# A change to a kernel

A Trainium2 kernel in raw Bass. Each change is traced through the code before it is run; then its result is given, and at the end why.

## The inputs

From the reference program:

~~~python
kernel_name = 'mk_prb_d2_jaxref_r4_50a30c'
~~~

The reference program's inputs, by name, type and shape:

~~~text
L0_attn_x: float32 [1, 4096, 256]
L0_attn_w_qkv: float32 [768, 256]
L0_attn_w_out: float32 [256, 256]
L0_attn_b_out: float32 [256]
L0_attn_proj: float32 [8, 32, 128]
L0_ffn_weight: float32 [256, 256]
L0_ffn_bias: float32 [256]
L1_attn_Wq: float32 [256, 256]
L1_attn_bq: float32 [256]
L1_attn_Wk: float32 [256, 256]
L1_attn_bk: float32 [256]
L1_attn_Wv: float32 [256, 256]
L1_attn_bv: float32 [256]
L1_attn_Wo: float32 [256, 256]
L1_attn_bo: float32 [256]
L1_attn_W1: float32 [256, 1024]
L1_attn_b1: float32 [1024]
L1_attn_W2: float32 [1024, 256]
L1_attn_b2: float32 [256]
L1_attn_g1: float32 [256]
L1_attn_beta1: float32 [256]
L1_attn_g2: float32 [256]
L1_attn_beta2: float32 [256]
L1_ffn_Wfc_s: float32 [256, 1024]
L1_ffn_bfc_s: float32 [1024]
L1_ffn_Wproj_s: float32 [1024, 256]
L1_ffn_bproj_s: float32 [256]
L1_ffn_Wr: float32 [256, 8]
L1_ffn_Wfc: float32 [8, 256, 1024]
L1_ffn_bfc: float32 [8, 1024]
L1_ffn_Wproj: float32 [8, 1024, 256]
L1_ffn_bproj: float32 [8, 256]
~~~

## The kernel

This version passes the check below. Parts that the changes do not touch are left out, as marked.

~~~python
from contextlib import ExitStack
import concourse.bass as bass
from concourse import mybir
f32 = mybir.dt.float32
bf16 = mybir.dt.bfloat16
u32 = mybir.dt.uint32
ALU = mybir.AluOpType
ACT = mybir.ActivationFunctionType
AX = mybir.AxisListType
P = 128
N_TOK = 4096
D = 256
DC = D // P
BLK = 512
NB = N_TOK // BLK
TPB = BLK // P
# ... lines 17 to 22 left out
HG = 4
NG = H1 // HG
PARTS = 3
Q_PART = (0, 0, 1, 1, 0, 2)
K_PART = (0, 1, 0, 1, 2, 0)
ROWS = HD1 * len(Q_PART)
KT = N_TOK // P
KB = N_TOK // BLK
HID = 1024
HC = HID // P
NE = 8
NT = N_TOK // P
# ... lines 35 to 42 stand in the diff
class Chain:
    def __init__(self, eng, sem):
        self.eng, self.sem, self.base, self.n = eng, sem, 0, 0
    def step(self, ins):
        self.n += 1
        ins.then_inc(self.sem, 1)
        self.eng.wait_ge(self.sem, self.base + self.n)
    def mark(self, ins):
        self.n += 1
        ins.then_inc(self.sem, 1)
def wait_alone(eng, sem, value, spare):
    eng.wait_ge(sem, value)
    eng.sem_inc(spare, 1)
# ... lines 56 to 65 left out
def front(nc, io, scr, LG, early):
    with ExitStack() as ctx:
        def sb(name, shape, dt=f32):
            return ctx.enter_context(nc.sbuf_tensor("f_" + name, shape, dt))
        S = semaphores(nc, ctx, "f", "x_load x2_load tab_load wq_load pj_load wr_load w_load ident_ok consts pchain zero_ok "
                 "p_fill p_drain x_fill x_drain f_fill f_drain w_fill w_drain b_fill b_drain g_fill g_drain c_fill c_drain "
                 "wd_fill wd_drain chain0 chain1 chain2 chainf chainw rstd0_in rstd0_out rstd1_in rstd1_out rstd2_out pool1 "
                 "xn_ready xd_ready feat xb_ready den_ready xn1_ready z_ready rot_ready hi_ready r1_ready mid_ready lo_ready "
                 "wq_ready turned bias_ok store_t store_p store_v store_r store_x store_z spare")
# ... lines 75 to 136 left out
        ROUNDS = NB + 3
# ... lines 138 to 143 left out
        def _(sp):
# ... lines 145 to 164 left out
            def shared_rows(i):
                n = SHARED[i]
                sp.wait_ge(S["store_t"], 16 * (n + 1))
                sp.dma_start(early["xT"][i], scr["xn1T"][:, n * BLK:(n + 1) * BLK].rearrange(
                    "(c p) n -> p c n", p=P)).then_inc(early["load"], 16)
            def shared_early():
                sp.wait_ge(S["xd_ready"], NB)
                sp.wait_ge(S["p_fill"], NB * NP_)
                sp.dma_start(early["wfs"], io["Wfc_s"].rearrange("(c p) n -> p c n", p=P)).then_inc(early["load"], 16)
                sp.dma_start(early["wps"], io["Wproj_s"].rearrange("(c p) n -> p c n", p=P)).then_inc(early["load"], 16)
                sp.dma_start(early["bias"][:], io["bfc_s"]).then_inc(early["load"], 16)
                shared_rows(0)
                shared_rows(1)
            for it in range(ROUNDS):
# ... lines 179 to 187 left out
                if it == 1:
                    sp.wait_ge(S["zero_ok"], 1)
                    sp.dma_start(scr["xs"].rearrange("(a p) c -> p a c", p=P),
                                 zero[:].unsqueeze(1).to_broadcast([P, SLOTS // P, D])).then_inc(S["store_z"], 16)
# ... lines 192 to 225 left out
        def _(pool):
# ... lines 227 to 250 left out
            for it in range(ROUNDS):
                p, a, b, d = blocks(it)
                if b is not None:
# ... lines 254 to 263 left out
                    G_.tensor_tensor(mr1[:], mr1[:], minus4[:], ALU.mult).then_inc(S["rstd2_out"], 1)
                    G_.tensor_tensor(rstd2[:], ve2[:], mhalf[:], ALU.pow).then_inc(S["rstd2_out"], 1)
                if d is not None:
                    if p is not None:
                        pool.wait_ge(S["xd_ready"], p + 1)
                    for m in range(4):
                        pool.wait_ge(S["hi_ready"], d * 4 + m + 1)
                        G_.tensor_tensor(rc[:, m, :], rc[:, m, :], parts[:, 0, m, :], ALU.subtract).then_inc(S["r1_ready"], 1)
                    for m in range(4):
                        pool.wait_ge(S["mid_ready"], d * 4 + m + 1)
                        G_.tensor_tensor(parts[:, 2, m, :], rc[:, m, :], parts[:, 1, m, :], ALU.subtract).then_inc(S["lo_ready"], 1)
                if a is not None:
                    if it == 1:
                        pool.wait_ge(S["w_load"], 16 * LOADS_W)
                        G_.tensor_tensor(bias0[:, 0, :], bias0[:, 0, :], bias0[:, 1, :], ALU.add).then_inc(S["bias_ok"], 1)
# ... lines 279 to 287 left out
        def _(act):
# ... lines 289 to 358 left out
        def _(dve):
# ... lines 360 to 380 left out
                wait_alone(dve, c.sem, c.base + c.n, S["spare"])
# ... lines 382 to 439 left out
            def turn(d, m):
                dve.wait_ge(S["c_fill"], d * NC + m + 1)
                if m == 0:
                    dve.wait_ge(S["tab_load"], 16 * (d + 1))
                    at_least(dve, S["lo_ready"], d * 4)
                n, odd = m // 2, m % 2
                bank = G[:, m % 2, :]
                to = rs if odd else rc
                V.scalar_tensor_tensor(to[:, 2 * n, :], bank, bqk[:, m:m + 1], tab[:, odd, :], ALU.add, ALU.mult).then_inc(S["turned"], 1)
                V.scalar_tensor_tensor(to[:, 2 * n + 1, :], bank, bqk[:, m:m + 1], tab[:, 1 - odd, :],
                                       ALU.add, ALU.mult).then_inc(S["c_drain"], 1)
            def rotate(d, n):
                dve.wait_ge(S["turned"], d * 4 + 2 * n + 2)
                dve.wait_ge(S["c_drain"], d * NC + 2 * n + 2)
                for m in (2 * n, 2 * n + 1):
                    V.tensor_tensor(rc[:, m, :], rc[:, m, :], rs[:, m, :],
                                    ALU.add if m % 2 else ALU.subtract).then_inc(S["rot_ready"], 1)
            def values(d, u):
# ... lines 458 to 460 left out
                V.tensor_tensor(va[:, 2 * u:2 * u + 2, :, 0:HD1],
                                G[:, u, :].rearrange("p (t h e) -> p t h e", t=2, e=HD1),
                                bvb[:].rearrange("p (h e) -> p h e", e=HD1).unsqueeze(1).to_broadcast([P, 2, H1, HD1]),
                                ALU.add).then_inc(S["c_drain"], 1)
# ... lines 465 to 504 left out
        def _(pe):
            T = nc.tensor
# ... lines 507 to 657 left out
def layouts(a):
# ... lines 659 to 661 left out
    halves = lambda w: c(np.concatenate([w[..., 0::2], w[..., 1::2]], -1))
    bq, bk = a["L1_attn_bq"], a["L1_attn_bk"]
    b4 = np.stack([bq[0::2], bq[1::2], bk[0::2], bk[1::2]], 1)
    freq = (1.0 / np.float32(10000.0) ** (np.arange(0, HD1, 2, dtype=np.float32) / np.float32(HD1))).astype(np.float32)
    ang = np.arange(N_TOK, dtype=np.float32)[None, :] * freq[:, None]
    pair = np.arange(P) % (HD1 // 2)
    rope = np.stack([np.cos(ang)[pair], np.sin(ang)[pair]], 1).astype(np.float32)
    return {
        "x": c(a["L0_attn_x"].reshape(N_TOK, D)),
        "wqkvT": c(a["L0_attn_w_qkv"].T), "woutT": c(a["L0_attn_w_out"].T),
        "proj": a["L0_attn_proj"], "b_out": a["L0_attn_b_out"],
        "ffn_w": a["L0_ffn_weight"], "ffn_bias": a["L0_ffn_bias"],
        "Wq": halves(a["L1_attn_Wq"]), "Wk": halves(a["L1_attn_Wk"]),
        "Wv": a["L1_attn_Wv"], "bv": a["L1_attn_bv"], "bqk": c(b4),
# ... lines 676 to 682 stand in the diff
        "Wfc_s": a["L1_ffn_Wfc_s"], "bfc_s": col(a["L1_ffn_bfc_s"]),
        "Wproj_s": a["L1_ffn_Wproj_s"], "bproj_s": a["L1_ffn_bproj_s"],
        "Wfc": a["L1_ffn_Wfc"], "bfc": c(a["L1_ffn_bfc"].reshape(NE, HC, P).transpose(2, 0, 1)),
        "Wproj": a["L1_ffn_Wproj"], "bproj": a["L1_ffn_bproj"],
    }
def scratch(nc):
    def dram(name, shape, dt=f32):
        return nc.dram_tensor("scr_" + name, shape, dt).ap()
    return {
        "resid": dram("resid", (N_TOK, D)), "xn1": dram("xn1", (N_TOK, D)), "xn1T": dram("xn1T", (D, N_TOK)),
        "xs": dram("xs", (SLOTS, D)), "ys": dram("ys", (SLOTS, D)), "va": dram("va", (N_TOK, H1 * 2 * HD1)),
        "qparts": dram("qparts", (PARTS, D, N_TOK), bf16), "kparts": dram("kparts", (PARTS, D, N_TOK), bf16),
        "att": dram("att", (NG, P, N_TOK)),
# ... lines 696 to 700 left out
SIDES = HG // 2
CHUNKS = HG * KT
# ... lines 703 to 709 left out
PERIOD = len(SCORE_BANKS)
# ... lines 711 to 714 left out
SHR = 4
SHALF = BLK // 2
HALVES = 2 * len(SHARED)
STEPS = HC * HALVES
SHARED_SORT, SHARED_LOAD = 6, 13
SHARED_TURN = SHARED_LOAD + PAIRS // 2
TURN_PERIOD = 14
EVENTS = SIDES * PAIRS
# ... lines 723 to 730 stand in the diff
    return HALF * side + HD1 * (r % LEADING)
def piece(r):
    return r // LEADING
def shift_row(side):
    return HALF * side + HD1 * (len(Q_PART) - LEADING)
# ... lines 736 to 739 left out
def attention(nc, io, scr, LG, share, slot, owner, pre, early):
    with ExitStack() as ctx:
        def sb(name, shape, dt=f32):
            return ctx.enter_context(nc.sbuf_tensor("a_" + name, shape, dt))
        def pb(name, shape, dt=f32):
            return ctx.enter_context(nc.psum_tensor("a_" + name, shape, dt))
        S = semaphores(nc, ctx, "a", "first load0 load1 ones_ok ident_ok pchain chain qk_done exp_done av_done o_copied "
# ... lines 747 to 749 left out
        load = (S["load0"], S["load1"])
        LOADS = SIDES * (NB + 1) * len(Q_PART) + 1
# ... lines 752 to 774 left out
        hT = scratch1[:, 0:SHR * SHALF].rearrange("p (r n) -> p r n", r=SHR)
# ... lines 776 to 783 left out
        def part(*shape):
            size = 1
            for d in shape:
                size *= d
            i = 0
            while ends[i] + size > homes[i][1]:
                i += 1
            v = homes[i][0][:, ends[i]:ends[i] + size]
            ends[i] += size
            return v.rearrange("p (a b) -> p a b", b=shape[1]) if len(shape) == 2 else v
        gt = [part(NT, NE) for _ in range(5)]
        g1s = [part(NT) for _ in range(3)]
        pick = [part(NT, NE) for _ in range(TOPK)]
# ... lines 797 to 805 stand in the diff
        def _(pool):
            nc.gpsimd.memset(tri, 1.0).then_inc(S["tchain"], 1)
            pool.wait_ge(S["tchain"], 1)
            nc.gpsimd.affine_select(out=tri, in_=tri, compare_op=ALU.is_gt, fill=0.0, base=0,
# ... lines 810 to 815 left out
                def step(ins):
                    at[0] += 1
                    ins.then_inc(S["shift"], 1)
                    pool.wait_ge(S["shift"], (n - 1) * SHIFT_STEPS + at[0])
# ... lines 820 to 840 left out
            for i, n in enumerate(SHARED):
                pool.wait_ge(S["sh_y"], 2 * (i + 1))
                nc.gpsimd.dma_start(scr["resid"][n * BLK:(n + 1) * BLK, :].rearrange("(t p) c -> p t c", p=P), YS[i],
                                    accum_op=ALU.add).then_inc(S["sh_store"], 16)
# ... lines 845 to 847 left out
            def scatter(i, n):
                j = i % 2
                pool.wait_ge(row_load[j], (i // 2 + 1) * 16)
                for t in range(TPB):
                    for k in range(TOPK):
                        pool.wait_ge(S["av_done"], (n + 1) * KT + (t * TOPK + k) * 3)
# ... lines 854 to 856 left out
            for n in range(1, NG * NB):
                shifts(n)
                i = n - FIRST_ROWS
                if i == 0:
                    pool.wait_ge(S["slots_ok"], TOPK)
# ... lines 862 to 864 left out
        def _(sp):
# ... lines 866 to 900 left out
            def store_out(n, G, b):
                sp.wait_ge(S["o_copied"], n + 2)
                sp.dma_start(scr["att"][G, :, bass.ds(b * BLK, BLK)], OS[:]).then_inc(S["att_store"], 16)
            def load_rows(i):
                j = i % 2
                if i >= 2:
                    sp.wait_ge(row_store[j], i // 2 * TPB * TOPK * 16)
                sp.dma_start(XR[j][:], scr["xn1"][i * BLK:(i + 1) * BLK, :].rearrange(
                    "(t p) c -> p t c", p=P)).then_inc(row_load[j], 16)
            def rows(n):
                if n == FIRST_ROWS - 1:
                    sp.wait_ge(S["owner_ok"], 1)
# ... lines 913 to 917 left out
            sp.dma_start(flat(num), io["tilenum"].partition_broadcast(P)).then_inc(S["num_load"], 16)
# ... lines 919 to 923 left out
            for G in range(NG):
# ... lines 925 to 928 left out
                    sp.wait_ge(S["av_done"], (n + 1) * KT)
                    load_group(G + 1)
                if G == NG - 1:
                    sp.wait_ge(S["av_done"], (n + 1) * KT)
# ... lines 933 to 939 stand in the diff
                    store_out(n + b - 1, G, b - 1)
                    store_negmax(n + b + 1, G % 2, b + 1)
                    rows(n + b)
                store_out(n + NB - 2, G, NB - 2)
# ... lines 944 to 949 left out
        def _(pe):
            T = nc.tensor
# ... lines 952 to 962 left out
            def negmax_transpose(k, n):
                wait_alone(pe, S["negmax_ready"], n + 1, S["spare"])
                T.transpose(negT_ps(k), negparts[:].rearrange("p s r c -> p (s r c)"), identb[:]).then_inc(S["negmax_turned"], 1)
# ... lines 966 to 981 left out
            def one_block(G, b, next1, next2):
                n, j = G * NB + b, G % 2
                event = first_event(n)
                for k in range(KT // 2):
# ... lines 986 to 989 left out
                    more = PERIOD * (k + 1) < CHUNKS
                    def part(d, p):
                        if d < HG or more:
                            return score(j, b, c + d, p)
                        return score(*next1, d - HG, p)
# ... lines 995 to 1000 left out
                    part(0, 1).then_inc(S["qk_done"], 1)
# ... lines 1002 to 1013 left out
                    part(1, 1).then_inc(S["qk_done"], 2)
# ... lines 1015 to 1024 left out
                    part(3, 1).then_inc(S["qk_done"], 1)
# ... lines 1026 to 1029 left out
                    part(4, 1).then_inc(S["qk_done"], 1)
# ... lines 1031 to 1035 left out
                    part(5, 1).then_inc(S["qk_done"], 1)
# ... lines 1037 to 1045 left out
                    part(7, 1).then_inc(S["qk_done"], 2)
# ... lines 1047 to 1093 left out
            pe.wait_ge(early["load"], 16 * (3 + len(SHARED)))
# ... lines 1095 to 1098 left out
            T.matmul(PS[:, 0, 0:NT * NE], tri, flat(both), start=True, stop=True).then_inc(S["counted"], 1)
            T.matmul(PS[:, 1, 0:NT * NE], ones, flat(both), start=True, stop=True).then_inc(S["counted"], 1)
            for g in range(SHARED_SORT, SHARED_LOAD):
                shared_step(g)
            pe.wait_ge(S["first"], FIRST * 16)
# ... lines 1104 to 1109 left out
            pe.wait_ge(load[0], (LOADS - FIRST) * 16)
# ... lines 1111 to 1125 left out
            for G in range(NG):
# ... lines 1127 to 1129 left out
                if not last:
                    pe.wait_ge(S["ones_ok"], 4 * SIDES)
                    pe.wait_ge(load[1 - j], (LOADS * ((G + 1) // 2 + 1) - (0 if G % 2 == 0 else FIRST)) * 16)
# ... lines 1133 to 1138 left out
        def _(act):
# ... lines 1140 to 1151 left out
            def spread(n, k):
                act.wait_ge(S["negmax_turned"], n + 1)
                if n:
                    act.wait_ge(S["negmax_load"], n * 16 * SIDES)
                nc.scalar.copy(negT[:], negT_ps(k)).then_inc(S["negmaxT_copied"], 1)
# ... lines 1157 to 1174 left out
            def shared_sums(i):
                act.wait_ge(S["sh_down"], HC * (i + 1))
                nc.scalar.copy(YS[i // 2][:, 2 * (i % 2):2 * (i % 2) + 2, :].rearrange("p t c -> p (t c)"),
                               OT[:, 0:2 * D]).then_inc(S["sh_y"], 1)
            act.wait_ge(early["load"], 16 * (3 + len(SHARED)))
# ... lines 1180 to 1192 left out
        def _(dve):
# ... lines 1194 to 1196 left out
            V.tensor_tensor(gt[0], LG[:], bcast(g1s[0], NE), ALU.subtract).then_inc(S["gate_in"], 1)
# ... lines 1198 to 1210 left out
            V.tensor_tensor(both, pick[0], pick[1], ALU.add).then_inc(S["both_ok"], 1)
            r.step(V.tensor_tensor(g1s[0], g1s[1], g1s[2], ALU.add))
            r.step(V.reciprocal(g1s[0], g1s[0]))
            for k in range(TOPK):
                r.step(V.tensor_tensor(share[:, k, :], g1s[1 + k], g1s[0], ALU.mult))
            rank, count = gt[0], gt[1]
            dve.wait_ge(S["counted"], 2)
            r.mark(V.tensor_copy(flat(rank), PS[:, 0, 0:NT * NE]))
            V.tensor_copy(flat(count), PS[:, 1, 0:NT * NE]).then_inc(S["tables_ok"], 1)
            def sorting():
# ... lines 1221 to 1223 left out
                yield
                for k, d in enumerate(ROUTE_STEPS):
                    a, b = run[k % 2], run[1 - k % 2]
                    r.mark(V.tensor_copy(b[:, 0:d, :], a[:, 0:d, :]))
                    r.step(V.tensor_tensor(b[:, d:NT, :], a[:, d:NT, :], a[:, 0:NT - d, :], ALU.add))
# ... lines 1229 to 1257 stand in the diff
                    yield
                    r.step(V.tensor_reduce(slotf, sel, AX.X, ALU.add))
                    yield
# ... lines 1261 to 1273 stand in the diff
                V.tensor_reduce(MX[n % 2][:, :, x], PS[:, bank:bank + SIDES, :], AX.X,
                                ALU.max).then_inc(S["mp_free"], SIDES)
            def maximum(n, e, side, bank, x):
                dve.wait_ge(S["mp_full"], e)
                V.reduce_max(MX[n % 2][:, side, x:x + 1], PS[:, bank, :], AX.X).then_inc(S["mp_free"], 1)
            def shifts_first():
# ... lines 1280 to 1283 left out
                c.step(V.tensor_tensor(sides, sides, negparts[:, :, 0, :], ALU.subtract))
# ... lines 1285 to 1314 left out
def routed_experts(nc, io, scr, owner, tt, pre):
    with ExitStack() as ctx:
        def sb(name, shape, dt=f32):
            return ctx.enter_context(nc.sbuf_tensor("e_" + name, shape, dt))
        S = semaphores(nc, ctx, "e", "turned rows_ready up_done hid_ready "
                 "down_done y_ready store0 store1 store2 spare")
        load = (pre["load0"], pre["load1"], pre["load2"])
        store = (S["store0"], S["store1"], S["store2"])
        ident = pre["ident"]
        WF, WP, BF, BP, XS = pre["WF"], pre["WP"], pre["BF"], pre["BP"], pre["XS"]
        xT = [sb(f"xT{j}", [P, DC, ET]) for j in range(EBUF)]
        hT = [sb(f"hT{j}", [P, HC, ET]) for j in range(EBUF)]
        Y = [sb(f"Y{j}", [P, ESUB, D]) for j in range(EBUF)]
        UPB = 4
        UP = ctx.enter_context(nc.psum_tensor("e_up", [P, UPB, BLK], f32))
        DN = ctx.enter_context(nc.psum_tensor("e_dn", [P, ESUB, BLK], f32))
        TP = ctx.enter_context(nc.psum_tensor("e_tp", [P, BLK], f32))
# ... lines 1332 to 1337 stand in the diff
            def tiles_begun(n):
                pool.wait_ge(S["up_done"], n * HC)
            tail_weights(pool, io, tt, lambda i: tiles_begun(EBUF + 3 * min(i, TAIL_BIG)))
            for i in range(2):
                first_rows(pool, scr, tt, i, lambda k: tiles_begun(TAIL_ROWS + (NTILE - TAIL_ROWS) * (i * TAIL_IN + k) // (2 * TAIL_IN)))
# ... lines 1343 to 1443 stand in the diff
                    attended(dve, V, tt, 0, j)
TAIL_IN = 3 + 2 * NG
TAIL_W = 12
TAIL_BIG = 5
TAIL_ROWS = EBUF + 3 * TAIL_BIG + 1
UPS = 2 * HC
TURN_Z = 6
NEXT_UP = HC + 3
def tail_tiles(nc, ctx, early):
    def sb(name, shape, dt=f32):
        return ctx.enter_context(nc.sbuf_tensor("t_" + name, shape, dt))
# ... lines 1455 to 1470 left out
    tt["xT"] = [sb(f"xT{j}", [P, DC, BLK]) for j in range(2)]
# ... lines 1472 to 1481 left out
def there(tt, name, i):
    if i < 2:
        return tt[f"early{i}"], TAIL_IN * 16
    each = 2 * NG if name == "sum" else 1
    rows = [n for n in range(2 + i % 2, i + 1, 2) if name != "xt" or n not in SHARED]
    return tt[f"{name}{i % 2}"], len(rows) * each * 16
def load_sums(eng, scr, tt, i, G, sem):
# ... lines 1489 to 1492 left out
    eng.dma_start(tt["DEN"][j][rows, k, :], heads[:, HD1:HD1 + 1, n].to_broadcast([HG, HD1, BLK])).then_inc(sem, 16)
def load_block(eng, scr, tt, i, name, src, sem):
    eng.dma_start(tt[name][i % 2][:], scr[src][i * BLK:(i + 1) * BLK, :].rearrange("(t p) c -> p t c", p=P)).then_inc(sem, 16)
def load_turned(eng, scr, tt, i, sem):
    eng.dma_start(tt["xT"][i % 2][:], scr["xn1T"][:, i * BLK:(i + 1) * BLK].rearrange("(c p) n -> p c n", p=P)).then_inc(sem, 16)
# ... lines 1498 to 1507 left out
def attended(dve, V, tt, i, k):
# ... lines 1509 to 1511 left out
    V.tensor_tensor(tt["attT"][:, k, :], tt["SUM"][j][:, k, :], tt["DEN"][j][:, k, :], ALU.mult).then_inc(tt["att_ready"], 1)
def tail(nc, io, scr, slot, share, tt, pre):
    with ExitStack() as ctx:
        def sb(name, shape, dt=f32):
            return ctx.enter_context(nc.sbuf_tensor("u_" + name, shape, dt))
        S = semaphores(nc, ctx, "u", "pchain chain bias_ok a_filled a_drained w_filled w_drained d_filled d_drained "
                 "rstd_in rstd_out z_ready mixed y_load0 y_load1 out_store")
        y_load = (S["y_load0"], S["y_load1"])
        XN1, RES, xT, attT = tt["XN1"], tt["RES"], tt["xT"], tt["attT"]
# ... lines 1521 to 1529 left out
        Y = sb("Y", [P, TPB, D])
        Z = sb("Z", [P, TPB, D])
        zT = sb("zT", [P, DC, BLK])
        HR = 4
        hT = sb("hT", [P, HR, BLK])
# ... lines 1535 to 1540 left out
        DN = ctx.enter_context(nc.psum_tensor("u_d", [P, 2, BLK], f32))
        pairs = lambda bank: bank.rearrange("p (t n) -> p t n", t=2)
# ... lines 1543 to 1554 left out
        def _(sp):
            def put(i):
                sp.wait_ge(S["d_drained"], 2 * (i + 1))
                sp.dma_start(io["out"][i * BLK:(i + 1) * BLK, :].rearrange("(t p) c -> p t c", p=P),
                             OUT[i % 2]).then_inc(S["out_store"], 16)
            for i in range(2, NB):
# ... lines 1561 to 1566 left out
                if i not in SHARED:
                    if i - 2 not in SHARED:
                        sp.wait_ge(S["a_filled"], use_up(i - 2, HC - 1) + 1)
# ... lines 1570 to 1576 left out
        def _(pool):
            nc.gpsimd.memset(mhalf[:], -0.5).then_inc(S["pchain"], 1)
            pool.wait_ge(S["pchain"], 1)
            for i in range(NB):
                if i >= 2:
                    pool.wait_ge(S["mixed"], (i - 1) * TPB)
                for t in range(TPB):
                    for k in range(TOPK):
                        n = i * TPB + t
                        nc.gpsimd.indirect_dma_start(
                            out=YG[i % 2][:, t, k, :], out_offset=None, in_=scr["ys"],
                            in_offset=bass.IndirectOffsetOnAxis(ap=slot[:, k, n:n + 1], axis=0)).then_inc(y_load[i % 2], 16)
# ... lines 1589 to 1591 left out
        def _(pe):
            T = nc.tensor
# ... lines 1594 to 1596 left out
            def turn(src, k, use):
                room(use)
                for t in range(TPB):
                    last = T.transpose(A[:, use % BANKS, t * P:(t + 1) * P], src[:, t, k * P:(k + 1) * P], ident[:])
                last.then_inc(S["a_filled"], 1)
# ... lines 1602 to 1615 left out
            def up(i, u):
                m, half, use = u % HC, u // HC, use_up(i, u)
                room(use)
                if u == 0:
                    pe.wait_ge(*there(tt, "xt", i))
                if u == HC:
                    pe.wait_ge(S["a_drained"], use_z(i, DC - 1) + 1)
                src = zT if half else xT[i % 2]
                for k in range(DC):
                    last = T.matmul(A[:, use % BANKS, :], up_w[half][:, k, m * P:(m + 1) * P], src[:, k, :],
                                    start=k == 0, stop=k == DC - 1)
                last.then_inc(S["a_filled"], 1)
            def down(i, u):
                m, half = u % HC, u // HC
                pe.wait_ge(S["a_drained"], use_up(i, u) + 1)
                for t in range(TPB):
                    if u == first_up(i) and i and t % 2 == 0:
                        pe.wait_ge(S["d_drained"], 2 * (i - 1) + t // 2 + 1)
                    last = T.matmul(DN[:, t // 2, t % 2 * D:(t % 2 + 1) * D], hT[:, u % HR, t * P:(t + 1) * P],
                                    down_w[half][:, m, :], start=u == first_up(i) and t % 2 == 0,
                                    stop=u == UPS - 1 and t % 2 == 1)
                    if u == UPS - 1 and t % 2:
                        last.then_inc(S["d_filled"], 1)
# ... lines 1639 to 1654 left out
        def _(act):
# ... lines 1656 to 1662 left out
            for i in range(NB):
                for u in range(first_up(i), UPS):
# ... lines 1665 to 1668 left out
                    nc.scalar.activation(hT[:, u % HR, :], A[:, use % BANKS, :], ACT.Relu if u >= HC else ACT.Gelu_apprx_tanh,
                                         bias=(tt["b1c"] if u >= HC else tt["bfs"])[:, m:m + 1]).then_inc(S["a_drained"], 1)
        @block.vector
        def _(dve):
# ... lines 1673 to 1675 left out
            def drain(i):
# ... lines 1677 to 1679 left out
                for u in range(2):
                    dve.wait_ge(S["d_filled"], 2 * i + u + 1)
                    V.tensor_tensor(OUT[j][:, 2 * u:2 * u + 2, :], pairs(DN[:, u, :]), RES[j][:, 2 * u:2 * u + 2, :],
                                    ALU.add).then_inc(S["d_drained"], 1)
            dve.wait_ge(tt["w_load"], TAIL_W * 16)
            c.step(V.tensor_tensor(bout[:], tt["b2b"][:], tt["bpb"][:], ALU.add))
            for i in range(NB):
# ... lines 1687 to 1689 left out
                for u in range(2):
                    dve.wait_ge(S["w_filled"], 2 * i + u + 1)
                    V.tensor_tensor(Y[:, 2 * u:2 * u + 2, :], pairs(W[:, u, :]), XN1[j][:, 2 * u:2 * u + 2, :],
                                    ALU.add).then_inc(S["w_drained"], 1)
# ... lines 1694 to 1702 left out
                V.tensor_scalar(ve[:], mv[:, :, 1], EPS, None, ALU.add).then_inc(S["rstd_in"], 1)
                dve.wait_ge(S["rstd_out"], i + 1)
                for t in range(TPB):
                    V.tensor_scalar(Z[:, t, :], Y[:, t, :], mv[:, t, 0:1], rstd[:, t:t + 1],
                                    ALU.subtract, ALU.mult).then_inc(S["z_ready"], 1)
# ... lines 1708 to 1716 left out
                dve.wait_ge(y_load[j], (i // 2 + 1) * TPB * TOPK * 16)
                for k in range(TOPK):
                    for t in range(TPB):
                        ins = V.scalar_tensor_tensor(RES[j][:, t, :], YG[j][:, t, k, :], share[:, k, i * TPB + t:i * TPB + t + 1],
# ... lines 1721 to 1729 left out
def early_memory(nc, ctx):
    early = semaphores(nc, ctx, "h", "load")
    early["K"] = ctx.enter_context(nc.sbuf_tensor("h_K", [P, HG, N_TOK], bf16))
    early["bias"] = ctx.enter_context(nc.sbuf_tensor("h_bias", [P, HC], f32))
    k = early["K"][:].rearrange("p h n -> p (h n)").bitcast(f32)
    end = [0]
    def part(size):
        a = end[0]
        end[0] = a + size
        return k[:, a:a + size]
# ... lines 1740 to 1752 left out
def first_experts(nc, ctx):
    pre = semaphores(nc, ctx, "p", "load0 load1 load2")
    pre["ident"] = ctx.enter_context(nc.sbuf_tensor("p_ident", [P, P], f32))
    pre["K"] = ctx.enter_context(nc.sbuf_tensor("p_K", [P, HG, N_TOK], bf16))
    pre["Q"] = ctx.enter_context(nc.sbuf_tensor("p_Q", [P, NB * HG * BLK], bf16))
    k = pre["K"][:].rearrange("p h n -> p (h n)").bitcast(f32)
    q = pre["Q"][:].bitcast(f32)
    ends = [0, 0]
    def part(mem, i, size):
        a = ends[i]
        ends[i] = a + size
        return mem[:, a:a + size]
    w = DC * HID
    big = [part(k, 0, w) for _ in range(4)] + [part(q, 1, w) for _ in range(2)]
    pre["WF"] = [v.rearrange("p (c n) -> p c n", c=DC) for v in big[0::2]]
    pre["WP"] = [v.rearrange("p (c n) -> p c n", c=HC) for v in big[1::2]]
    pre["XS"] = [part(q, 1, ESUB * D).rearrange("p (t c) -> p t c", t=ESUB) for _ in range(EBUF)]
    pre["BP"] = [part(q, 1, D) for _ in range(EBUF)]
# ... lines 1771 to 1781 stand in the diff
    sp.dma_start(pre["BP"][j], io["bproj"][one, :].rearrange("o n -> (o n)").partition_broadcast(P)).then_inc(load, 16)
def program(nc, io):
    scr = scratch(nc)
    with ExitStack() as ctx:
        share = ctx.enter_context(nc.sbuf_tensor("g_share", [P, TOPK, NT], f32))
        slot = ctx.enter_context(nc.sbuf_tensor("g_slot", [P, TOPK, NT], u32))
        owner = ctx.enter_context(nc.sbuf_tensor("g_owner", [P, NTILE], u32))
        LG = ctx.enter_context(nc.sbuf_tensor("g_logits", [P, NT, NE], f32))
        early = early_memory(nc, ctx)
        front(nc, io, scr, LG, early)
        pre = first_experts(nc, ctx)
        attention(nc, io, scr, LG, share, slot, owner, pre, early)
# ... lines 1794 to 1803 left out
    io = {name: nc.dram_tensor(name, a.shape, mybir.dt.from_np(a.dtype), kind="ExternalInput").ap()
          for name, a in arrays.items()}
# ... lines 1806 to 1809 left out
~~~

## The check

Each version is built for the chip and then run in the instruction-level simulator with its race detector on. The run must end, and the outputs must be finite and agree with the reference within bounds. A version can fail by a data race, a semaphore race, a deadlock, NaN or inf, wrong values, a read of memory that it has not written, or a refusal by the build. The simulator fills memory that was never written with NaN and refuses most reads of bytes that still belong to an earlier tile.

## Change 1, to the kernel above

~~~diff
--- before.py
+++ after.py
@@ -35,8 +35,11 @@
 TOPK = 2
 ET = 256
 ESUB = ET // P
-NTILE = (N_TOK * TOPK + NE * (ET - 1)) // ET
-SLOTS = NTILE * ET
+UNITS = (N_TOK * TOPK + NE * (P - 1)) // P
+NPAIR = N_TOK * TOPK // ET
+NSINGLE = UNITS - ESUB * NPAIR
+NTILE = NPAIR + NSINGLE
+SLOTS = UNITS * P
 EBUF = 3
 def semaphores(nc, ctx, phase, names):
     return {n: ctx.enter_context(nc.semaphore(f"{phase}_{n}")) for n in names.split()}
@@ -676,7 +679,8 @@
         "g1c": col(a["L1_attn_g1"]), "be1c": col(a["L1_attn_beta1"]),
         "Wr": a["L1_ffn_Wr"],
         "rope": c(rope), "idxkey": np.tile(np.arange(NE, 0, -1, dtype=np.float32), NT),
-        "tilenum": np.repeat(np.arange(NTILE, dtype=np.float32), NE),
+        "tilenum": np.repeat(np.concatenate([np.arange(NPAIR), NPAIR + np.arange(NSINGLE) // ESUB,
+                                             np.arange(NSINGLE)]).astype(np.float32), NE),
         "Wo": a["L1_attn_Wo"], "bo": a["L1_attn_bo"],
         "W1": a["L1_attn_W1"], "b1c": col(a["L1_attn_b1"]), "W2": a["L1_attn_W2"], "b2": a["L1_attn_b2"],
         "g2c": col(a["L1_attn_g2"]), "be2c": col(a["L1_attn_beta2"]),
@@ -723,8 +727,9 @@
 HEAD_EVENTS = SIDES * (PAIRS + LEAD)
 TURN_CHUNK = PERIOD * TURN_PERIOD + HG + 3
 RING = 12
-SORT_WORDS = 10 * NT * NE + 2 * P + 2 * NTILE * NE + NTILE + 4 * NT + 3 * NE - 2 * TPB * D
-FIRST_ROWS = 3
+NUMS = NTILE + NSINGLE
+SORT_WORDS = 10 * NT * NE + 2 * P + 2 * NUMS * NE + 2 * NUMS + 4 * NT + 13 * NE - 2 * TPB * D
+FIRST_ROWS = 4
 SHIFT_STEPS = 2
 SOFT_SCALE = float(HD1) ** -0.5
 def main_row(side, r):
@@ -797,9 +802,13 @@
         idxkey, both, sel = part(NT, NE), part(NT, NE), part(NT, NE)
         run, place = gt[2:4], gt[4]
         tri, ones = part(P), part(P)
-        slotf, first = part(NT), part(NE)
-        tiles = [part(NE) for _ in range(2)]
-        num, past, ownf = part(NTILE, NE), part(NTILE, NE), part(NTILE)
+        slotf, first, later = part(NT), part(NE), part(NE)
+        units, turnover = part(NE), part(NE)
+        each = part(ESUB, NE)
+        tiles = [part(ESUB, NE) for _ in range(2)]
+        bound = part(ESUB)
+        num, past, ownf = part(NUMS, NE), part(NUMS, NE), part(NUMS)
+        alone = part(NSINGLE)
         flat = lambda t: t.rearrange("p t e -> p (t e)")
         block = ctx.enter_context(nc.Block())
         @block.gpsimd
@@ -933,7 +942,7 @@
                     for j in range(2):
                         sp.wait_ge(row_store[j], NB // 2 * TPB * TOPK * 16)
                     for j in range(EBUF):
-                        fetch_expert(sp, io, scr, owner, pre, j, j)
+                        fetch_expert(sp, io, scr, owner, pre, j, *tile_of(0, j))
                 rows(n)
                 store_negmax(n + 1, G % 2, 1)
                 for b in range(1, NB - 1):
@@ -1229,29 +1238,58 @@
                     yield
                 upto = run[len(ROUTE_STEPS) % 2]
                 spare = run[1 - len(ROUTE_STEPS) % 2]
-                r.step(V.tensor_scalar(tiles[0], upto[:, NT - 1, :], 1.0 / ET, (ET - 1.0) / ET - 0.498, ALU.mult, ALU.add))
-                yield
-                r.step(V.tensor_scalar(tiles[0], tiles[0], 2.0 ** 23, None, ALU.add))
-                yield
-                r.step(V.tensor_scalar(tiles[0], tiles[0], -2.0 ** 23, None, ALU.add))
-                yield
-                r.step(V.tensor_copy(first, tiles[0]))
+                def nearest(t):
+                    r.step(V.tensor_scalar(t, t, 2.0 ** 23, None, ALU.add))
+                    yield
+                    r.step(V.tensor_scalar(t, t, -2.0 ** 23, None, ALU.add))
+                    yield
+                pairs, odd = each[:, 0, :], each[:, 1, :]
+                r.step(V.tensor_scalar(units, upto[:, NT - 1, :], 1.0 / P, (P - 1.0) / P - 0.498, ALU.mult, ALU.add))
+                yield
+                yield from nearest(units)
+                r.step(V.tensor_scalar(pairs, units, 1.0 / ESUB, -0.25, ALU.mult, ALU.add))
+                yield
+                yield from nearest(pairs)
+                r.step(V.scalar_tensor_tensor(odd, pairs, -float(ESUB), units, ALU.mult, ALU.add))
+                yield
+                r.step(V.tensor_copy(tiles[0], each))
                 yield
                 for k, d in enumerate((1, 2, 4)):
-                    a, b = tiles[k % 2], tiles[1 - k % 2]
-                    r.mark(V.tensor_copy(b[:, 0:d], a[:, 0:d]))
-                    r.step(V.tensor_tensor(b[:, d:NE], a[:, d:NE], a[:, 0:NE - d], ALU.add))
+                    x, y = tiles[k % 2], tiles[1 - k % 2]
+                    r.mark(V.tensor_copy(y[:, :, 0:d], x[:, :, 0:d]))
+                    r.step(V.tensor_tensor(y[:, :, d:NE], x[:, :, d:NE], x[:, :, 0:NE - d], ALU.add))
                     yield
                 end = tiles[1]
-                r.step(V.tensor_tensor(first, end, first, ALU.subtract))
-                yield
-                r.step(V.tensor_scalar(first, first, float(ET), None, ALU.mult))
+                lone, full = bound[:, 0:1], bound[:, 1:2]
+                r.mark(V.tensor_scalar(lone, end[:, 0, NE - 1:NE], float(ESUB), float(ESUB * NPAIR), ALU.mult, ALU.max))
+                r.mark(V.tensor_scalar(full, end[:, 0, NE - 1:NE], float(ESUB), -float(UNITS), ALU.mult, ALU.add))
+                r.step(V.tensor_tensor(tiles[0], end, each, ALU.subtract))
+                yield
+                r.step(V.tensor_scalar(later, tiles[0][:, 1, :], lone, None, ALU.add))
+                yield
+                r.step(V.tensor_scalar(units, later, float(UNITS), None, ALU.is_equal))
+                yield
+                r.step(V.scalar_tensor_tensor(later, units, full, later, ALU.mult, ALU.add))
+                yield
+                r.mark(V.tensor_scalar(first, tiles[0][:, 0, :], float(ET), None, ALU.mult))
+                r.step(V.tensor_scalar(turnover, pairs, float(ET), None, ALU.mult))
+                yield
+                r.step(V.scalar_tensor_tensor(later, later, float(P), first, ALU.mult, ALU.subtract))
+                yield
+                r.step(V.tensor_tensor(later, later, turnover, ALU.subtract))
                 yield
                 r.step(V.tensor_tensor(place, upto[:], count, ALU.subtract))
                 yield
                 r.step(V.tensor_tensor(spare, place, rank, ALU.add))
                 yield
-                r.step(V.tensor_tensor(place, spare, first.unsqueeze(1).to_broadcast([P, NT, NE]), ALU.add))
+                over_tiles = lambda v: v.unsqueeze(1).to_broadcast([P, NT, NE])
+                r.step(V.tensor_tensor(place, spare, over_tiles(turnover), ALU.is_ge))
+                yield
+                r.step(V.tensor_tensor(place, place, over_tiles(later), ALU.mult))
+                yield
+                r.step(V.tensor_tensor(spare, spare, over_tiles(first), ALU.add))
+                yield
+                r.step(V.tensor_tensor(place, place, spare, ALU.add))
                 yield
                 for k in range(TOPK):
                     r.step(V.tensor_tensor(sel, place, pick[k], ALU.mult))
@@ -1261,13 +1299,29 @@
                     V.tensor_copy(slot[:, k, :], slotf).then_inc(S["slots_ok"], 1)
                     dve.wait_ge(S["slots_ok"], k + 1)
                     yield
-                r.step(V.tensor_tensor(past, num, end.unsqueeze(1).to_broadcast([P, NTILE, NE]), ALU.is_ge))
+                r.step(V.tensor_scalar(lone, lone, -float(ESUB * NPAIR), None, ALU.add))
+                yield
+                r.step(V.tensor_scalar(alone, num[:, NTILE:NUMS, 0], lone, None, ALU.is_ge))
+                yield
+                r.step(V.tensor_scalar(num[:, NTILE:NUMS, :], num[:, NTILE:NUMS, :], lone, None, ALU.subtract))
+                yield
+                r.mark(V.tensor_tensor(past[:, 0:NTILE, :], num[:, 0:NTILE, :],
+                                       end[:, 0, :].unsqueeze(1).to_broadcast([P, NTILE, NE]), ALU.is_ge))
+                r.step(V.tensor_tensor(past[:, NTILE:NUMS, :], num[:, NTILE:NUMS, :],
+                                       end[:, 1, :].unsqueeze(1).to_broadcast([P, NSINGLE, NE]), ALU.is_ge))
                 yield
                 r.step(V.tensor_reduce(ownf, past, AX.X, ALU.add))
                 yield
                 r.step(V.tensor_scalar(ownf, ownf, NE - 1.0, None, ALU.min))
                 yield
-                V.tensor_copy(owner[:], ownf).then_inc(S["owner_ok"], 1)
+                paired, single = ownf[:, NPAIR:NTILE], ownf[:, NTILE:NUMS]
+                r.step(V.tensor_tensor(single, single, paired, ALU.subtract))
+                yield
+                r.step(V.tensor_tensor(single, single, alone, ALU.mult))
+                yield
+                r.step(V.tensor_tensor(paired, paired, single, ALU.add))
+                yield
+                V.tensor_copy(owner[:], ownf[:, 0:NTILE]).then_inc(S["owner_ok"], 1)
             c = Chain(dve, S["chain"])
             def two_maxima(n, e, bank, x):
                 dve.wait_ge(S["mp_full"], e)
@@ -1332,6 +1386,7 @@
         LOADS = EXPERT_LOADS
         ROUNDS = NTILE // EBUF
         assert ROUNDS * EBUF == NTILE
+        MIXED, WHOLE = (ESUB, ESUB, 1), (ESUB, ESUB, ESUB)
         block = ctx.enter_context(nc.Block())
         @block.gpsimd
         def _(pool):
@@ -1343,101 +1398,119 @@
         @block.sync
         def _(sp):
             start_at_one(sp, S["y_ready"], *store)
-            def put(j, n):
-                sp.dma_start(scr["ys"][bass.ds(n * ET, ET), :].rearrange("(t p) c -> p t c", p=P),
-                             Y[j][:]).then_inc(store[j], 16)
-            with sp.Fori(0, ROUNDS - 1) as g:
+            def put(g, j, tile):
+                n, slot, subs = tile
+                sp.wait_ge(S["y_ready"], (g * EBUF + j + 1) * ESUB + 1)
+                sp.dma_start(scr["ys"][bass.ds(slot, subs * P), :].rearrange("(t p) c -> p t c", p=P),
+                             Y[j][:, 0:subs, :]).then_inc(store[j], 16)
+            with sp.Fori(0, NSINGLE - 1) as g:
                 for j in range(EBUF):
-                    n = g * EBUF + j
-                    sp.wait_ge(S["y_ready"], (n + 1) * ESUB + 1)
-                    put(j, n)
-                    fetch_expert(sp, io, scr, owner, pre, j, n + EBUF)
+                    put(g, j, tile_of(g, j))
+                    fetch_expert(sp, io, scr, owner, pre, j, *tile_of(g + 1, j))
             for j in range(EBUF):
-                n = (ROUNDS - 1) * EBUF + j
-                sp.wait_ge(S["y_ready"], (n + 1) * ESUB + 1)
-                put(j, n)
+                put(NSINGLE - 1, j, tile_of(NSINGLE - 1, j))
+                fetch_expert(sp, io, scr, owner, pre, j, *later_tile(NSINGLE, j))
+            with sp.Fori(NSINGLE, ROUNDS - 1) as g:
+                for j in range(EBUF):
+                    put(g, j, later_tile(g, j))
+                    fetch_expert(sp, io, scr, owner, pre, j, *later_tile(g + 1, j))
+            for j in range(EBUF):
+                put(ROUNDS - 1, j, later_tile(ROUNDS - 1, j))
             for j in range(EBUF):
                 sp.wait_ge(store[j], ROUNDS * 16 + 1)
         @block.tensor
         def _(pe):
             T = nc.tensor
-            def turn(j, n):
+            def turn(j, n, subs):
                 pe.wait_ge(S["rows_ready"], n + 1)
-                for t in range(ESUB):
+                for t in range(subs):
                     for k in range(DC):
                         last = T.transpose(TP[:, k * ET + t * P:k * ET + (t + 1) * P], XS[j][:, t, k * P:(k + 1) * P], ident[:])
                 last.then_inc(S["turned"], 1)
-            def up(j, n, m):
+            def up(j, n, m, subs):
                 u = n * HC + m
                 pe.wait_ge(S["hid_ready"], u + 1)
                 for k in range(DC):
-                    last = T.matmul(UP[:, m % UPB, 0:ET], WF[j][:, k, m * P:(m + 1) * P], xT[j][:, k, :],
+                    last = T.matmul(UP[:, m % UPB, 0:subs * P], WF[j][:, k, m * P:(m + 1) * P], xT[j][:, k, 0:subs * P],
                                     start=k == 0, stop=k == DC - 1)
                 last.then_inc(S["up_done"], 1)
-            def down(j, n, m):
+            def down(j, n, m, subs):
                 pe.wait_ge(S["hid_ready"], n * HC + m + 1 + UPB)
-                for t in range(ESUB):
+                for t in range(subs):
                     if m == 0:
                         pe.wait_ge(S["y_ready"], n * ESUB + 1)
                     last = T.matmul(DN[:, t, 0:D], hT[j][:, m, t * P:(t + 1) * P], WP[j][:, m, :],
                                     start=m == 0, stop=m == HC - 1)
                     if m == HC - 1:
-                        last.then_inc(S["down_done"], 1)
-            def tile(j, n, following):
+                        last.then_inc(S["down_done"], ESUB // subs)
+            def tile(j, n, subs, following):
                 for m in range(1, HC):
-                    up(j, n, m)
-                    down(j, n, m - 1)
+                    up(j, n, m, subs)
+                    down(j, n, m - 1, subs)
                     if m == 4 and following:
                         pe.wait_ge(following[0], following[1])
-                        turn(following[2], n + 1)
+                        turn(following[2], n + 1, following[3])
                 if following:
                     pe.wait_ge(S["rows_ready"], n + 1 + 1 + 1)
-                    up(following[2], n + 1, 0)
-                down(j, n, HC - 1)
-            pe.wait_ge(load[0], LOADS * 16)
-            turn(0, 0)
-            pe.wait_ge(S["rows_ready"], 2)
-            up(0, 0, 0)
-            with pe.Fori(0, ROUNDS - 1) as g:
+                    up(following[2], n + 1, 0, following[3])
+                down(j, n, HC - 1, subs)
+            def one_round(g, subs, last):
                 for j in range(EBUF):
                     nxt = (j + 1) % EBUF
-                    tile(j, g * EBUF + j, (load[nxt], (g + 1 + (j + 1) // EBUF) * LOADS * 16, nxt))
-            for j in range(EBUF):
-                n = (ROUNDS - 1) * EBUF + j
-                tile(j, n, (load[j + 1], ROUNDS * LOADS * 16, j + 1) if j + 1 < EBUF else None)
+                    more = (load[nxt], (g + 1 + (j + 1) // EBUF) * LOADS * 16, nxt, subs[nxt])
+                    tile(j, g * EBUF + j, subs[j], None if last and j == EBUF - 1 else more)
+            pe.wait_ge(load[0], LOADS * 16)
+            turn(0, 0, ESUB)
+            pe.wait_ge(S["rows_ready"], 2)
+            up(0, 0, 0, ESUB)
+            with pe.Fori(0, NSINGLE) as g:
+                one_round(g, MIXED, False)
+            with pe.Fori(NSINGLE, ROUNDS - 1) as g:
+                one_round(g, WHOLE, False)
+            one_round(ROUNDS - 1, WHOLE, True)
         @block.scalar
         def _(act):
             act.sem_inc(S["hid_ready"], UPB)
-            with act.Fori(0, ROUNDS) as g:
+            def one_round(g, subs):
                 for j in range(EBUF):
                     act.wait_ge(load[j], (g + 1) * LOADS * 16)
                     for m in range(HC):
                         act.wait_ge(S["up_done"], (g * EBUF + j) * HC + m + 1)
-                        nc.scalar.activation(hT[j][:, m, :], UP[:, m % UPB, 0:ET], ACT.Gelu_apprx_tanh,
+                        nc.scalar.activation(hT[j][:, m, 0:subs[j] * P], UP[:, m % UPB, 0:subs[j] * P], ACT.Gelu_apprx_tanh,
                                              bias=BF[j][:, m:m + 1]).then_inc(S["hid_ready"], 1)
+            with act.Fori(0, NSINGLE) as g:
+                one_round(g, MIXED)
+            with act.Fori(NSINGLE, ROUNDS) as g:
+                one_round(g, WHOLE)
         @block.vector
         def _(dve):
             V = nc.vector
             dve.sem_inc(S["rows_ready"], 1)
-            def spread(j, n):
+            def spread(j, n, subs):
                 dve.wait_ge(S["turned"], n + 1)
-                V.tensor_copy(xT[j][:].rearrange("p c n -> p (c n)"), TP[:]).then_inc(S["rows_ready"], 1)
-            def finish(j, n, g):
-                for t in range(ESUB):
-                    dve.wait_ge(S["down_done"], n * ESUB + t + 1)
+                V.tensor_copy(xT[j][:, :, 0:subs * P],
+                              TP[:].rearrange("p (c n) -> p c n", c=DC)[:, :, 0:subs * P]).then_inc(S["rows_ready"], 1)
+            def finish(j, n, g, subs):
+                for t in range(subs):
+                    dve.wait_ge(S["down_done"], n * ESUB + (t + 1) * (ESUB // subs))
                     if t == 0:
                         dve.wait_ge(store[j], g * 16 + 1)
-                    V.tensor_tensor(Y[j][:, t, :], DN[:, t, 0:D], BP[j], ALU.add).then_inc(S["y_ready"], 1)
-            spread(0, 0)
-            with dve.Fori(0, ROUNDS - 1) as g:
+                    V.tensor_tensor(Y[j][:, t, :], DN[:, t, 0:D], BP[j], ALU.add).then_inc(S["y_ready"], ESUB // subs)
+            def one_round(g, subs):
                 for j in range(EBUF):
-                    spread((j + 1) % EBUF, g * EBUF + j + 1)
-                    finish(j, g * EBUF + j, g)
+                    nxt = (j + 1) % EBUF
+                    spread(nxt, g * EBUF + j + 1, subs[nxt])
+                    finish(j, g * EBUF + j, g, subs[j])
+            spread(0, 0, ESUB)
+            with dve.Fori(0, NSINGLE) as g:
+                one_round(g, MIXED)
+            with dve.Fori(NSINGLE, ROUNDS - 1) as g:
+                one_round(g, WHOLE)
             for j in range(EBUF):
                 n = (ROUNDS - 1) * EBUF + j
                 if j + 1 < EBUF:
-                    spread(j + 1, n + 1)
-                finish(j, n, ROUNDS - 1)
+                    spread(j + 1, n + 1, ESUB)
+                finish(j, n, ROUNDS - 1, ESUB)
                 if j < DC:
                     if j == 0:
                         dve.wait_ge(*there(tt, "sum", 0))
@@ -1771,11 +1844,21 @@
     pre["BF"] = [part(q, 1, HC) for _ in range(EBUF)]
     return pre
 EXPERT_LOADS = 5
-def fetch_expert(sp, io, scr, owner, pre, j, n):
+def tile_of(g, j):
+    if isinstance(g, int) and g >= NSINGLE:
+        return later_tile(g, j)
+    if j == EBUF - 1:
+        return NPAIR + g, ESUB * NPAIR * P + g * P, 1
+    return g * ESUB + j, g * (ESUB * ET) + j * ET, ESUB
+def later_tile(g, j):
+    n = g * EBUF + (j - NSINGLE)
+    return n, g * (EBUF * ET) + (j - NSINGLE) * ET, ESUB
+def fetch_expert(sp, io, scr, owner, pre, j, n, slot, subs):
     load = pre[f"load{j}"]
     e = sp.value_load(owner[0:1, bass.ds(n, 1)], min_val=0, max_val=NE - 1)
     one = bass.ds(e, 1)
-    sp.dma_start(pre["XS"][j], scr["xs"][bass.ds(n * ET, ET), :].rearrange("(t p) c -> p t c", p=P)).then_inc(load, 16)
+    sp.dma_start(pre["XS"][j][:, 0:subs, :], scr["xs"][bass.ds(slot, subs * P), :].rearrange(
+        "(t p) c -> p t c", p=P)).then_inc(load, 16)
     sp.dma_start(pre["WF"][j], io["Wfc"][one, :, :].rearrange("o (c p) n -> p (o c) n", p=P)).then_inc(load, 16)
     sp.dma_start(pre["BF"][j], io["bfc"][:, one, :].rearrange("p o c -> p (o c)")).then_inc(load, 16)
     sp.dma_start(pre["WP"][j], io["Wproj"][one, :, :].rearrange("o (c p) n -> p (o c) n", p=P)).then_inc(load, 16)
~~~

### Trace

1. Hunks in order.
 - Constants: `UNITS`, `NPAIR`, `NSINGLE`, `NTILE`, `SLOTS` (shapes of `xs`, `ys`, `owner`).
 - `tilenum` gets a second number table.
 - `NUMS`, `SORT_WORDS`, and `FIRST_ROWS` 3 to 4.
 - New sort parts: `later`, `units`, `turnover`, `each`, wider `tiles`, `bound`, `alone`.
 - First `fetch_expert` calls use `tile_of(0, j)`.
 - `sorting`: slots and owner recomputed, with more yields.
 - Experts: `put`, `turn`, `up`, `down`, `tile`, activation, `spread`, `finish` take `subs`; `y_ready`, `down_done` steps scale; loops split at `NSINGLE`.
 - New `tile_of`, `later_tile`.

2. Numbers. `UNITS` = (8192+1016)//128 = 71, `NPAIR` = 32, `NSINGLE` = 7, `NTILE` = 39, `SLOTS` = 9088. `ROUNDS` = 13, so the assert holds. The zero fill of `xs` writes 71 blocks of 128 rows, all of `SLOTS`.

3. Sort memory. The parts take 10 pieces of 256 words, `tri` and `ones` 256, `num` and `past` 2*368, `ownf` 46, `alone` 7, 4*32, ten `NE` = 80, `bound` 2: 3815 words. `SORT_WORDS` is 1828, plus the 2048 it subtracts: 3876. Does fragmentation eat the 61 spare words? If the other homes hold 1024 each, the first takes four `gt`; the second takes 256+96+512, then `tri` to 992 and `slotf` to 1024, with no hole. One home of 2048 also ends full. The `homes` list is left out. Growth is 245 words per partition, about 1 KB.

4. Unit counts. `units` rounds count/128 + 0.4942: 0 gives 0, 1 gives 0.502 to 1, 128 gives 1.494 to 1, 129 gives 1.502 to 2. `pairs` rounds units/2 - 0.25: 2k gives k, 2k+1 gives k. `odd` = units - 2*pairs. `nearest` is consumed with `yield from`, so its steps do execute.

5. Prefix sums. Distances 1, 2, 4 go tiles0 to 1, 1 to 0, 0 to 1, so `end = tiles[1]` is right. A marked copy and the stepped add write disjoint columns. `step` waits for `self.base + self.n`, which includes the marks, so the two `bound` writes are complete before `lone` is read.

6. Slots. For rank r below `turnover` the slot is `first + r`. Otherwise `place` = later*128 - first - turnover, plus spare + first, giving later*128 + r - turnover. Each in-place write is stepped.

7. Can singles run past unit 70? `lone` = max(2*pairs total, 64). With pair total 32, at most 7 are odd (total 71), units 64 to 70. With 33 pairs, at most 5, units 66 to 70. With 31 pairs and 8 odd, the eighth would be unit 71. There `units` is 1, and `full` = 62 - 71 moves it to 62, the free pair tile 31. Its owner counts all eight ends, clamped to 7. Eight odd experts make the displaced one expert 7, so owner and data agree. With 28 pairs and 8 odd it goes to unit 56, tile 28, also owner 7. If expert 7 is even, its changed `later` is used by none of its picked tokens.

8. Owners of tiles 32 to 38. The second table is 0 to 6, `alone` is s >= lone - 64, and `num` is then shifted by that amount. `single` minus `paired`, times `alone`, plus `paired` selects correctly. When pair 32 exists, singles 0 and 1 both carry number 32 in the first table, so both halves get its expert. `num` is now overwritten in place; its load must be complete. The removed `past` line read it with no wait between it and the slot loop, so that wait lies in left-out lines before both reads.

9. Tile schedule. Round 0 is tiles 0, 1, 32; round 6 is 12, 13, 38 at slot 8192+768 = 8960, ending at 9088. `later_tile(7, 0)` is 21-7 = 14, slot 3584 = 14*256. Round 12, j=2 is tile 31. All 39 are covered once.

10. SP counts. The first loop does g = 0..5, then round 6 is put and round 7 fetched. The loop 7..11 fetches 8..12, and the last puts are round 12. Thirteen loads and stores per buffer match `ROUNDS * 16 + 1`.

11. Semaphores with one subtile. n = 2: `down_done` goes from 4 to 6 by one increment of 2, and `finish` waits 2*2 + 1*2 = 6. `y_ready` goes from 5 to 7, and `put(0, 2)` waits (3)*2+1 = 7. `down` for n = 3 waits 7. With two subtiles each step is 1 as before. None of these waits can pass before its data.

12. Loop borders. PE runs mixed 0..6, whole 7..11, then 12 with `last`. Round 6, j=2 prepares j=0 with `subs[0]` = 2, which is round 7's size. DVE has the same split with `spread(0, 0, ESUB)` first; ACT runs 0..6 and 7..12. For `last`, j=0 waits 13 loads, as before.

13. Does a short tile expose unwritten bytes? `turn` writes TP columns 0:128 and 256:384; `spread` reads exactly those through the (c n) view. `up` reads `xT` 0:128, ACT writes `hT` 0:128, and `down` reads t = 0 only. `XS`, `Y` and the DRAM rows are cut by the same `subs`.

14. Reuse. `turn` still waits for `rows_ready`, `spread` for `turned`, `finish` for `store[j]`. The pool's `tiles_begun` counts `up_done` at HC per tile, unchanged.

15. `FIRST_ROWS` = 4: scatter i = 7 moves from n = 10 to 11. The att layout (32 rows per head, denominator at row `HD1`) implies `HD1` = 16 and `NG` = 4, so the last group starts at n = 24 and its `row_store` wait is met.

16. Can SP stall at n = 3 on `owner_ok`? `sorting` has about 45 yields against about 27 before. If the DVE can take too few before it needs a later `store_negmax`, a deadlock follows. The stall is one block later than before, but the lines that drive `sorting` are left out, so this stays open.

17. Builder points: `NPAIR + g`, a negative constant in `later_tile`, and `Fori(7, 12)` have no printed objection; values stay at 14 or more. Register use on SP grows a little.

18. Weighing: slot, owner and semaphore arithmetic all close, even in the overflow case. The riskiest new access is the single store at `bass.ds(slot, subs * P)`, closed by 8960 + 128 = `SLOTS`. The remaining risk is the pacing of the longer sort, then space or registers. The forecast is a pass.

Verdict before the run: it passes the check (chance of passing: 77 in 100).

### Result

The version passed the check. It also gave the right result on a Trainium2 chip.

## Why change 1 passed

A near version failed with a data race:

~~~text
RaceCondition: Single-core race (core 0)
WRITE(a_RT) without proper synchronization with prior op READ(a_RT) which is DVE instruction #1043, but this WRITE is only synchronized with DVE instructions through #1038.
Prior Instruction I-44835 : DVE TensorScalarPtr out=[dt.float32@a_RT_set+1760:[[1828, 128], [1, 7]]] in=[dt.float32@a_RT_set+1290:[[1828, 128], [8, 7]], dt.float32@a_RT_set+976:[[1828, 128], [1, 1]]] op0=AluOpType.is_ge reverse0=False op1=AluOpType.bypass reverse1=False apply_transpose=False is_tensor_scalar_addr=False is_scalar_tensor_tensor=False is_tensor_tensor_scan=False negate_second_output=False  update:S[a_rchain]++1
[cut]
~~~

From that version to this one:

~~~diff
--- before.py
+++ after.py
@@ -1302,5 +1302,6 @@
                 r.step(V.tensor_scalar(lone, lone, -float(ESUB * NPAIR), None, ALU.add))
                 yield
-                r.mark(V.tensor_scalar(alone, num[:, NTILE:NUMS, 0], lone, None, ALU.is_ge))
+                r.step(V.tensor_scalar(alone, num[:, NTILE:NUMS, 0], lone, None, ALU.is_ge))
+                yield
                 r.step(V.tensor_scalar(num[:, NTILE:NUMS, :], num[:, NTILE:NUMS, :], lone, None, ALU.subtract))
                 yield
~~~

The sort now reads the second table in `num[:, NTILE:NUMS, 0]` to form `alone`, then subtracts `lone` from that same table in place. The passing code uses `r.step(V.tensor_scalar(alone, ...))` followed by `yield`; `step` increments the chain semaphore and waits for it, so the read has finished before the overwrite starts.

The near version had `r.mark`, which increments without waiting. Its message names the prior read: output at word 1760, inputs at 1290 with step 8 and count 7, and at 976, `is_ge`. Packing the parts in order gives `lone` at 976, `num` at 978, so `num[:, NTILE, 0]` at 978 + 312 = 1290, and `alone` at 1760. That is the `alone` line. The later write is not printed, but is very likely the in-place subtraction, the next line and the one the changed wait protects. It was synchronized with DVE only through #1038, while the read is #1043.

The deciding rule comes from the message: a DVE write needs a wait that covers an earlier DVE read of the same words, or an explicit drain between the two. The Trainium skill's VectorE page reports a same-engine hazard on shared data only for a read after a write, so it does not settle this direction. What a chip does with the near version is not run.

The trace in hindsight. The forecast rested on steps 2 to 14, whose numbers recount correctly: 71 units, 39 tiles, 3815 of 3876 words; so do step 16's 27 against 45 yields. Step 8 passed over the line the near version broke: it says "`num` is then shifted by that amount" and checks only that the load of `num` is complete, never the order between the `alone` read and the shift. Step 6 tested its in-place writes for waits; the owner part got no such test.

Steps 3, 8, 15 and 16 leaned on left-out lines. The message's row of 1828 words and its offsets confirm step 3's packing in that home. The pass settles the pacing of `sorting`, the space and the register doubts for this version.

To carry over. When a change overwrites a table in place on VectorE, find the last earlier instruction that reads it and check that a wait that covers that read, here `step` and not `mark`, or an explicit drain lies between the two, even on one engine.
